# A change to a kernel

A Trainium2 kernel in raw Bass. Each change is traced through the code before it is run; then its result is given, and at the end why.

## The inputs

The reference program's inputs, by name, type and shape:

~~~text
x: float32 [8, 512, 256]
ctx_1024: float32 [8, 1024, 256]
mask_BxSxS2_bk0: bool [8, 512, 1024]
L0_xattn_w_q: float32 [256, 256]
L0_xattn_w_k: float32 [256, 256]
L0_xattn_w_v: float32 [256, 256]
L0_xattn_w_o: float32 [256, 256]
L0_ffn_w_router: float32 [256]
L0_ffn_W_qkv: float32 [768, 256]
L0_ffn_W_out: float32 [256, 256]
L0_ffn_g1: float32 [256]
L0_ffn_g2: float32 [256]
L0_ffn_W1: float32 [682, 256]
L0_ffn_W2: float32 [682, 256]
L0_ffn_W3: float32 [256, 682]
~~~

## The kernel

This version passes the check below. Parts that the changes do not touch are left out, as marked.

~~~python
from contextlib import ExitStack
import concourse.bass as bass
from concourse import mybir
P = 128
B = 8
S = 512
SK = 1024
D = 256
H = 16
HD = D // H
KC = D // P
QT = S // P
KT = SK // P
M2 = 2
H8 = H // M2
G = 4
HG = H // G
# ... lines 18 to 23 left out
ROW_MASK = NPAIR * HD
ROW_MAX = ROW_MASK + 1
ROWS = ROW_MAX + 3
CAP = 128
DFF = 682
FT = 6
# ... lines 30 to 40 left out
def take(eng, sem, n=1):
    eng.wait_ge(sem, n)
    eng.sem_inc(sem, -n)
def program(nc, io, out):
    dram = lambda name, shape, dt: nc.dram_tensor(name, shape, dt, kind="Internal").ap()
    ks_dram = dram("ks_scratch", (B, M2, ROWS, H8, SK), BF16)
    qs_dram = dram("qs_scratch", (B, M2, ROWS, H8, S), BF16)
    v_dram = dram("v_scratch", (B, SK, D), F32)
    mask_dram = dram("mask_scratch", (B, S, SK), BF16)
    with ExitStack() as top:
        sb = lambda name, shape, dt=F32: top.enter_context(nc.sbuf_tensor(name, shape, dt))
        bank = [top.enter_context(nc.psum_tensor(f"bank{i}", [P, 512], F32)) for i in range(4, 8)]
# ... lines 53 to 60 left out
def project_phase(nc, top, io, ks_dram, qs_dram, v_dram, banks, ident, flags, flags_i):
    with ExitStack() as ctx:
        sb = lambda name, shape, dt=F32: ctx.enter_context(nc.sbuf_tensor(name, shape, dt))
        sem = lambda name: top.enter_context(nc.semaphore(name))
        wq, wk, wv = (sb(n, [P, KC, D]) for n in ("wq_sb", "wk_sb", "wv_sb"))
        x_sb = [sb(f"x_in{i}", [P, QT, D]) for i in range(2)]
# ... lines 67 to 132 left out
            def load(b, i):
                take(sp, x_free)
                sp.dma_start(x_sb[i][:], io["x"][b].rearrange("(t p) d -> p t d", p=P)).then_inc(x_in[i], 16)
                take(sp, mask_free)
                sp.dma_start(mask_u8[i][:], io["mask"][b].rearrange("(t p) k -> p t k", p=P)).then_inc(mask_in[i], 16)
                take(sp, ctx_free)
                sp.dma_start(ctx_sb[i][:], io["ctxT"][b].rearrange("(c p) k -> p c k", p=P)).then_inc(ctx_in[i], 16)
            def store(b):
                for m in range(M2):
                    take(sp, parts_ready[m], 3)
                    for parts, dst, runs in ((parts_q[m], qs_dram, Q_RUNS), (parts_k[m], ks_dram, K_RUNS)):
                        blocks = dst[b, m, 0:ROW_MASK].rearrange("(r d) h k -> (d h) r k", d=HD)
                        for j, r0, n, step in runs:
                            src = parts[:, j, :].unsqueeze(1)
                            sp.dma_start(blocks[:, r0:r0 + (n - 1) * step + 1:step, :],
                                         src.broadcast_to([P, n, src.shape[2]])).then_inc(parts_stored[m], 16)
                take(sp, v_sb_ready)
                sp.dma_start(v_dram[b].rearrange("(t p) n -> p t n", p=P), v_sb[:]).then_inc(v_stored, 16)
                take(sp, rows_ready)
                for m in range(M2):
                    sp.dma_start(ks_dram[b, m, ROW_MASK], k_row[0:1, :].unsqueeze(1).broadcast_to([1, H8, SK])
                                 ).then_inc(rows_stored, 16)
                    sp.dma_start(qs_dram[b, m, ROW_MASK], nf_row[0:1, :].unsqueeze(1).broadcast_to([1, H8, S])
                                 ).then_inc(rows_stored, 16)
# ... lines 157 to 314 left out
        def _(pe):
# ... lines 316 to 320 left out
            with pe.Fori(0, B // 2) as bb:
                for i in range(2):
# ... lines 323 to 351 left out
                    for n in range(2):
                        dst = use_bank(f"c{n}")
# ... lines 354 to 367 left out
            nc.tensor.transpose(banks[7][0:1, 0:B * M2], bound[:], ident[0:B * M2, 0:B * M2]).then_inc(bound_t_ready, 1)
def maximum_phase(nc, top, io, ks_dram, qs_dram, mask_dram, pair_bank, bank, ident, flags_i):
    with ExitStack() as ctx:
        sb = lambda name, shape, dt=F32: ctx.enter_context(nc.sbuf_tensor(name, shape, dt))
        sem = lambda name: top.enter_context(nc.semaphore(name))
        ks = sb("max_ks", [P, H8, SK], BF16)
        qs = sb("max_qs", [P, H8, S], BF16)
        mask_u8 = sb("max_mask_in", [P, QT, SK], U8)
        mask_bf = sb("max_mask_bf", [P, QT, SK], BF16)
        mask_fix = sb("max_mask_fix", [P, QT, SK], BF16)
# ... lines 378 to 382 left out
        parts = sb("max_parts", [H8, 3, S], BF16)
# ... lines 384 to 392 left out
        def _(sp):
            general = sp.value_load(flags_i[0:1, 0:1], min_val=0, max_val=1)
            with sp.If(general == 1):
                with sp.Fori(0, B) as b:
                    sp.dma_start(mask_u8[:], io["mask"][b].rearrange("(t p) k -> p t k", p=P)).then_inc(mask_in, 16)
                    take(sp, mask_done)
                    sp.dma_start(mask_dram[b].rearrange("(t p) k -> p t k", p=P), mask_fix[:]).then_inc(mask_stored, 16)
                    for m in range(M2):
                        sp.dma_start(ks[0:ROW_MAX], ks_dram[b, m, 0:ROW_MAX]).then_inc(qk_in, 16)
                        sp.dma_start(qs[0:ROW_MAX], qs_dram[b, m, 0:ROW_MAX]).then_inc(qk_in, 16)
# ... lines 403 to 408 left out
        def _(dve):
            general = dve.value_load(flags_i[0:1, 0:1], min_val=0, max_val=1)
            with dve.If(general == 1):
                nc.vector.tensor_scalar(lower[:], ident[:], -BIG, None, ALU.mult).then_inc(lower_ready, 1)
                dve.sem_inc(s_read[0], 1)
                dve.sem_inc(s_read[1], 1)
                with dve.Fori(0, B) as b:
# ... lines 416 to 425 left out
                    dve.sem_inc(mask_ready, 1)
# ... lines 427 to 445 left out
        def _(pe):
            general = pe.value_load(flags_i[0:1, 0:1], min_val=0, max_val=1)
# ... lines 448 to 468 left out
def main_phase(nc, top, io, out, ks_dram, qs_dram, v_dram, mask_dram, pair_bank, bank, ident, flags_i):
    o_bank, misc = bank[0:2], bank[2:4]
    with ExitStack() as ctx:
        sb = lambda name, shape, dt=F32: ctx.enter_context(nc.sbuf_tensor(name, shape, dt))
        sem = lambda name: top.enter_context(nc.semaphore(name))
        ks = sb("ks", [P, G, HG, SK], BF16)
        qs = sb("qs", [P, G, HG, S], BF16)
        v_in_sb = [sb(f"v_in_sb{i}", [P, KT, HG * HD]) for i in range(2)]
        va = sb("va", [P, KT, G, HG, 32])
        probs = [sb(f"probs{i}", [P, HG, S]) for i in range(2)]
        mask_fix = sb("mask_fix", [P, QT, SK], BF16)
# ... lines 480 to 482 left out
        o_t = sb("o_t", [P, G, S])
        wo = sb("wo", [P, G, D])
        wqkv = sb("wqkv", [P, KC, 3 * D])
        wout = sb("wout", [P, KC, D])
        w1, w2 = (sb(n, [P, KC, FT * P]) for n in ("w1", "w2"))
        w3 = sb("w3", [P, FT, D])
        wr_b, g1_b, g2_b = (sb(n, [P, D]) for n in ("wr_b", "g1_b", "g2_b"))
        iota_r = sb("iota_r", [P, CAP])
        before = sb("before", [P, QT, S], BF16)
# ... lines 492 to 500 stand in the diff
        veps = sb("veps2", [P, QT])
# ... lines 502 to 516 stand in the diff
        k_block = sb("k_block", [P, M2, H8, CAP])
        p_t = k_block[:].rearrange("p m h k -> p (m h) k")
        sc = sb("sc", [P, H, CAP])
        s_max = sb("s_max", [P, H])
        s_den = sb("s_den", [P, H])
        o_s = sb("o_s", [P, D])
# ... lines 523 to 529 stand in the diff
        rows_set, group_in = sem("rows_set"), [sem(f"group_in{g}") for g in range(G)]
        group_free, v_in, v_in_free = sem("group_free"), [sem(f"v_in{i}") for i in range(2)], sem("v_in_free")
        va_ready, va_free = sem("va_ready"), sem("va_free")
        maskfix_in, maskfix_free = sem("maskfix_in"), sem("maskfix_free")
        s_ready, s_read = [sem(f"s_ready{i}") for i in range(2)], [sem(f"s_read{i}") for i in range(2)]
        o_ready, o_free, ot_ready, ot_free = sem("o_ready"), sem("o_free"), sem("ot_ready"), sem("ot_free")
        misc_free = [sem(f"misc_free{i}") for i in range(2)]
# ... lines 537 to 543 stand in the diff
        qv_ready, k_ready, qv_sb, kb_ready = sem("qv_ready"), sem("k_ready"), sem("qv_sb"), sem("kb_ready")
# ... lines 545 to 550 stand in the diff
        out_ready, out_stored = sem("out_ready"), sem("out_stored")
        block = ctx.enter_context(nc.Block())
        N_W = 4 + 1 + 1 + 1 + 1 + 2 + 3
        @block.sync
        def _(sp):
            general = sp.value_load(flags_i[0:1, 0:1], min_val=0, max_val=1)
            take(sp, w_zero)
            wo_rows = io["woT"].rearrange("(g j d) n -> j d g n", g=G, j=HG)
            for j in range(HG):
                sp.dma_start(wo[32 * j:32 * j + HD], wo_rows[j]).then_inc(w_in, 16)
            sp.dma_start(wqkv[:], io["wqkvT"].rearrange("(c p) n -> p c n", p=P)).then_inc(w_in, 16)
            sp.dma_start(wout[:], io["woutT"].rearrange("(c p) n -> p c n", p=P)).then_inc(w_in, 16)
            sp.dma_start(w1[:, :, 0:DFF], io["w1T"].rearrange("(c p) n -> p c n", p=P)).then_inc(w_in, 16)
            sp.dma_start(w2[:, :, 0:DFF], io["w2T"].rearrange("(c p) n -> p c n", p=P)).then_inc(w_in, 16)
            full = DFF // P
            sp.dma_start(w3[:, 0:full], io["w3T"][0:full * P].rearrange("(c p) n -> p c n", p=P)).then_inc(w_in, 16)
            sp.dma_start(w3[0:DFF - full * P, full], io["w3T"][full * P:DFF]).then_inc(w_in, 16)
# ... lines 568 to 598 stand in the diff
            nc.gpsimd.memset(wo[:], 0.0)
            for t in (w1, w2, w3):
                nc.gpsimd.memset(t[:], 0.0)
            pool.drain().then_inc(w_zero, 1)
            nc.gpsimd.memset(ks[ROW_MASK:ROWS], 1.0)
# ... lines 604 to 612 left out
            for t in range(QT):
                nc.gpsimd.affine_select(out=before[:, t], in_=before[:, t], compare_op=ALU.is_gt, fill=0.0,
                                        base=t * P, pattern=[[-1, S]], channel_multiplier=1)
            nc.gpsimd.affine_select(out=block_of[:], in_=block_of[:], compare_op=ALU.is_ge, fill=0.0,
                                    base=0, pattern=[[-HD, H8]], channel_multiplier=1)
            nc.gpsimd.affine_select(out=causal[:], in_=causal[:], compare_op=ALU.is_ge, fill=-1e30,
                                    base=0, pattern=[[-1, CAP]], channel_multiplier=1)
            pool.drain()
            nc.gpsimd.affine_select(out=block_of[:], in_=block_of[:], compare_op=ALU.is_gt, fill=0.0,
                                    base=HD, pattern=[[HD, H8]], channel_multiplier=-1)
            pool.drain().then_inc(consts, 1)
            def spread_v(g):
                take(pool, v_in[g % 2], 16)
                take(pool, va_free)
                nc.gpsimd.tensor_copy(va[:, :, g, :, 0:HD], v_in_sb[g % 2][:].rearrange("p t (h d) -> p t h d", h=HG)
                                      ).then_inc(va_ready, 1)
                pool.drain().then_inc(v_in_free, 1)
            def rms(col):
                take(pool, ms_ready)
                nc.gpsimd.tensor_scalar(ms[:, col + 1:col + 2], ms[:, col:col + 1], 1.0 / D, RMS_EPS, ALU.mult, ALU.add)
# ... lines 633 to 662 stand in the diff
                take(act, s_ready[pr])
                nc.scalar.activation(probs[s % 2][:, 2 * pr:2 * pr + 2, :], pair_bank[pr][:], ACT.Exp,
                                     scale=HD ** -0.5).then_inc(s_read[pr], 1)
# ... lines 666 to 673 stand in the diff
                                     ).then_inc(misc_free[1], 1)
# ... lines 675 to 682 stand in the diff
                nc.scalar.activation(sc[:], sc[:], ACT.Exp, scale=HD ** -0.5).then_inc(p_ready, 1)
                act.drain().then_inc(den_ready, 1)
            elif stage.startswith("pT"):
                n = int(stage[2])
                take(act, pT_ready)
                nc.scalar.activation(p_t[:, 4 * n:4 * n + 4, :], misc[n % 2][:].rearrange("p (h k) -> p h k", h=4), ACT.Copy
                                     ).then_inc(misc_free[n % 2], 1)
                if n == 3:
# ... lines 691 to 715 stand in the diff
            dve.sem_inc(group_free, 1)
            dve.sem_inc(va_free, 1)
            nc.vector.tensor_copy(o_sb[:], o_bank[g % 2][:]).then_inc(o_free, 1)
            dve.drain()
            nc.vector.transpose(den[:], o_sb[:])
            dve.drain()
            nc.vector.reciprocal(inv[:], den[:].rearrange("p (c r) -> p c r", r=32)[:, :, HD])
            dve.drain()
            nc.vector.tensor_copy(den[:].rearrange("p (c r) -> p c r", r=32), inv[:].unsqueeze(2).broadcast_to([P, S // 32, 32]))
            dve.drain()
            nc.vector.transpose(den2[:], den[:])
            dve.drain()
            if g == 0:
# ... lines 729 to 735 stand in the diff
            dve.drain()
            if stage == "x1":
# ... lines 738 to 748 stand in the diff
                for t in range(QT):
                    nc.vector.bn_aggr(mv[:, t], stats[:, t])
                dve.drain().then_inc(var2_ready, 1)
            elif stage == "y":
                take(dve, rstd2_ready)
                for t in range(QT):
                    nc.vector.tensor_scalar(y[:, t], x1[:, t], mv[:, t, 0:1], rstd[:, t:t + 1], ALU.subtract, ALU.mult)
                dve.drain().then_inc(y_ready, 1)
                for t in range(QT):
                    nc.vector.scalar_tensor_tensor(out=prod[:], in0=y[:, t], scalar=1.0, in1=wr_b[:], op0=ALU.mult,
                                                   op1=ALU.mult, accum_out=score[:, t:t + 1])
# ... lines 760 to 776 stand in the diff
                nc.vector.tensor_copy(x_sel[:], misc[1][:, 0:D]).then_inc(misc_free[1], 1)
                dve.drain()
                square_sum(dve, x_sel[:], 0)
                take(dve, rms_ready)
                nc.vector.scalar_tensor_tensor(out=hid[:], in0=x_sel[:], scalar=ms[:, 0:1], in1=g1_b[:],
                                               op0=ALU.mult, op1=ALU.mult).then_inc(hid_ready, 1)
# ... lines 783 to 792 stand in the diff
                    take(dve, sc_ready)
                    nc.vector.tensor_tensor(sc[:, 4 * n:4 * n + 4], misc[n % 2][:].rearrange("p (h k) -> p h k", h=4),
                                            causal[:].unsqueeze(1).broadcast_to([P, 4, CAP]), ALU.add
                                            ).then_inc(misc_free[n % 2], 1)
# ... lines 797 to 799 left out
                nc.vector.tensor_tensor(sc[:], sc[:], s_max[:].unsqueeze(2).broadcast_to([P, H, CAP]), ALU.subtract
                                        ).then_inc(scm_ready, 1)
            elif stage == "sum":
                take(dve, den_ready)
# ... lines 804 to 810 stand in the diff
                                        misc[0][:, 0:D].rearrange("p (h d) -> p h d", h=H),
                                        s_den[:].unsqueeze(2).broadcast_to([P, H, HD]), ALU.mult
                                        ).then_inc(misc_free[0], 1)
                dve.drain().then_inc(os_ready, 1)
            elif stage == "hid2":
# ... lines 816 to 859 stand in the diff
            dve.sem_inc(maskfix_free, 1)
            dve.sem_inc(group_free, G)
            dve.sem_inc(va_free, G)
            dve.sem_inc(v_in_free, 2)
            dve.sem_inc(o_free, 2)
            dve.sem_inc(ot_free, 1)
# ... lines 866 to 886 stand in the diff
                take(pe, group_in[g], 32)
            for pr in range(2):
                if s > 0:
                    take(pe, s_read[pr])
# ... lines 891 to 899 left out
                last.then_inc(s_ready[pr], 1)
        def values(pe, s):
# ... lines 902 to 905 left out
            for j in range(HG):
                last = nc.tensor.matmul(o_bank[g % 2][32 * j:32 * j + 32], va[:, t, g, j], probs[s % 2][:, j],
# ... lines 908 to 924 stand in the diff
                pe.sem_inc(maskfix_free, 1)
            values(pe, G * KT - 1)
        def transposes(dst, srcs):
            for n, src in enumerate(srcs):
                last = nc.tensor.transpose(dst[:, n * P:(n + 1) * P], src, ident[:])
            return last
        def product(dst, pairs):
            for n, (a, c) in enumerate(pairs):
# ... lines 933 to 972 stand in the diff
                m = int(stage[2])
                if m == 0:
# ... lines 975 to 980 left out
            elif stage in ("pT0", "pT1"):
                m = int(stage[2])
                if m == 0:
                    take(pe, p_ready)
                for e in range(2):
# ... lines 986 to 1052 stand in the diff
    from concourse import mybir
    from concourse.bass_utils import run_bass_kernel_spmd
    c = np.ascontiguousarray
# ... lines 1056 to 1076 left out
    io = {n: nc.dram_tensor(f"in_{n}", v.shape, mybir.dt.from_np(v.dtype), kind="ExternalInput").ap()
# ... lines 1078 to 1082 left out
~~~

## The check

Each version is built for the chip and then run in the instruction-level simulator with its race detector on. The run must end, and the outputs must be finite and agree with the reference within bounds. A version can fail by a data race, a semaphore race, a deadlock, NaN or inf, wrong values, a read of memory that it has not written, or a refusal by the build. The simulator fills memory that was never written with NaN and refuses most reads of bytes that still belong to an earlier tile.

## Change 1, to the kernel above

~~~diff
--- before.py
+++ after.py
@@ -492,9 +492,9 @@
         block_of = sb("block_of2", [P, H8])
         causal = sb("causal", [P, CAP])
         neg_half = sb("neg_half2", [P, QT])
-        x_sb = sb("x_sb", [P, QT, D])
         x1 = sb("x1", [P, QT, D])
         y = sb("y", [P, QT, D])
+        base = sb("base", [P, QT, D])
         out_sb = sb("out_sb", [P, QT, D])
         stats = sb("stats2", [P, QT, 6])
         mv = sb("mv2", [P, QT, 2])
@@ -502,15 +502,16 @@
         rstd = sb("rstd2", [P, QT])
         prod = sb("prod", [P, D])
         score = sb("score", [P, QT])
+        all_scores = sb("all_scores", [P, S])
         ties = sb("ties", [P, S])
-        ahead = sb("ahead", [P, S])
         rank = sb("rank", [P, QT])
         sel = sb("sel", [P, QT, CAP])
         sel_t = sb("sel_t", [P, S])
         x_sel = sb("x_sel", [P, D])
-        square = sb("square", [P, D])
+        x_keep = sb("x_keep", [P, D])
         ms = sb("ms", [P, 4])
         hid = sb("hid", [P, D])
+        hid2 = sb("hid2", [P, D])
         hid_t = sb("hid_t", [P, KC, CAP])
         q_t = sb("q_t", [P, KC, CAP])
         v_s = sb("v_s", [P, D])
@@ -523,7 +524,8 @@
         os_t = sb("os_t", [P, KC, CAP])
         att = sb("att", [P, D])
         r1 = sb("r1", [P, D])
-        sig = sb("sig", [P, 3 * P])
+        sig = [sb(f"sig{r}", [P, 3 * P]) for r in range(2)]
+        up = [sb(f"up{r}", [P, 3 * P]) for r in range(2)]
         gate = sb("gate", [P, FT, P])
         delta = sb("delta", [P, D])
         w_zero, w_in, consts, lower_set = sem("w_zero"), sem("w2_in"), sem("consts"), sem("lower_set")
@@ -537,7 +539,7 @@
         xres_in, xres_free = sem("xres_in"), sem("xres_free")
         wo_ready, var2_ready, rstd2_ready, y_ready = sem("wo_ready"), sem("var2_ready"), sem("rstd2_ready"), sem("y_ready")
         score_ready, spread_ready, sel_ready = sem("score_ready"), sem("spread_ready"), sem("sel_ready")
-        base_ready = sem("base_ready")
+        base_ready, base_free, all_ready = sem("base_ready"), sem("base_free"), sem("all_ready")
         gather_ready, selT_ready, selT_sb = sem("gather_ready"), sem("selT_ready"), sem("selT_sb")
         ms_ready, rms_ready, hid_ready, hidT_ready, hidT_sb = (
             sem("ms_ready"), sem("rms_ready"), sem("hid_ready"), sem("hidT_ready"), sem("hidT_sb"))
@@ -545,6 +547,7 @@
         sc_ready, scm_ready, p_ready, den_ready = sem("sc_ready"), sem("scm_ready"), sem("p_ready"), sem("p_sum")
         pT_ready, pT_sb, pv_ready, os_ready = sem("pT_ready"), sem("pT_sb"), sem("pv_ready"), sem("os_ready")
         osT_ready, osT_sb, att_ready = sem("osT_ready"), sem("osT_sb"), sem("att_ready")
+        hid2_ready, hid2T_ready, hid2T_sb = sem("hid2_ready"), sem("hid2T_ready"), sem("hid2T_sb")
         u_ready, w_ready, sig_ready, sig_used, gate_ready = (
             sem("u_ready"), sem("w_ready"), sem("sig_ready"), sem("sig_used"), sem("gate_ready"))
         ff_ready, delta_ready, scat_ready = sem("ff_ready"), sem("delta_ready"), sem("scat_ready")
@@ -568,31 +571,39 @@
             for dst, name in ((wr_b, "w_router"), (g1_b, "g1"), (g2_b, "g2")):
                 sp.dma_start(dst[:], io[name].partition_broadcast(P)).then_inc(w_in, 16)
             take(sp, rows_set)
-            def load(b):
-                for g in range(G):
-                    m, h0 = g // (G // M2), (g % (G // M2)) * HG
-                    take(sp, group_free)
-                    sp.dma_start(ks[0:ROW_MAX, g], ks_dram[b, m, 0:ROW_MAX, h0:h0 + HG, :]).then_inc(group_in[g], 16)
-                    sp.dma_start(qs[0:ROWS, g], qs_dram[b, m, :, h0:h0 + HG, :]).then_inc(group_in[g], 16)
-                    if g == G - 1:
-                        with sp.If(general == 1):
-                            take(sp, maskfix_free)
-                            sp.dma_start(mask_fix[:], mask_dram[b].rearrange("(t p) k -> p t k", p=P)).then_inc(maskfix_in, 16)
-                    take(sp, v_in_free)
-                    src = v_dram[b].rearrange("(t p) n -> p t n", p=P)[:, :, g * HG * HD:(g + 1) * HG * HD]
-                    sp.dma_start(v_in_sb[g % 2][:], src).then_inc(v_in[g % 2], 16)
+            def load_group(b, g):
+                m, h0 = g // (G // M2), (g % (G // M2)) * HG
+                take(sp, group_free)
+                sp.dma_start(ks[0:ROW_MAX, g], ks_dram[b, m, 0:ROW_MAX, h0:h0 + HG, :]).then_inc(group_in[g], 16)
+                sp.dma_start(qs[0:ROWS, g], qs_dram[b, m, :, h0:h0 + HG, :]).then_inc(group_in[g], 16)
+                if g == G - 1:
+                    with sp.If(general == 1):
+                        take(sp, maskfix_free)
+                        sp.dma_start(mask_fix[:], mask_dram[b].rearrange("(t p) k -> p t k", p=P)).then_inc(maskfix_in, 16)
+                take(sp, v_in_free)
+                src = v_dram[b].rearrange("(t p) n -> p t n", p=P)[:, :, g * HG * HD:(g + 1) * HG * HD]
+                sp.dma_start(v_in_sb[g % 2][:], src).then_inc(v_in[g % 2], 16)
+            def load_x(b):
                 take(sp, xres_free)
-                sp.dma_start(x_sb[:], io["x"][b].rearrange("(t p) d -> p t d", p=P)).then_inc(xres_in, 16)
+                sp.dma_start(x1[:], io["x"][b].rearrange("(t p) d -> p t d", p=P)).then_inc(xres_in, 16)
             def store(b):
                 take(sp, out_ready)
                 sp.dma_start(out[b].rearrange("(t p) d -> p t d", p=P), out_sb[:]).then_inc(out_stored, 16)
-            load(0)
-            load(1)
-            with sp.Fori(2, B) as b:
-                load(b)
+            for g in range(G):
+                load_group(0, g)
+            for b in range(2):
+                load_x(b)
+                for g in range(G):
+                    load_group(b + 1, g)
+            with sp.Fori(2, B - 1) as b:
+                load_x(b)
+                for g in range(G - 1):
+                    load_group(b + 1, g)
                 store(b - 2)
-            store(B - 2)
-            store(B - 1)
+                load_group(b + 1, G - 1)
+            load_x(B - 1)
+            for b in range(B - 3, B):
+                store(b)
             sp.wait_ge(out_stored, 16)
         @block.gpsimd
         def _(pool):
@@ -633,30 +644,40 @@
                 pool.drain()
                 nc.gpsimd.tensor_tensor(ms[:, col:col + 1], ms[:, col + 1:col + 2], neg_half[:, 0:1], ALU.pow
                                         ).then_inc(rms_ready, 1)
-            def norm_and_base():
+            def norm():
                 take(pool, var2_ready)
                 nc.gpsimd.tensor_scalar(veps[:], mv[:, :, 1], LN_EPS, None, ALU.add)
                 pool.drain()
                 nc.gpsimd.tensor_tensor(rstd[:], veps[:], neg_half[:], ALU.pow).then_inc(rstd2_ready, 1)
+            def make_base():
                 take(pool, y_ready)
-                nc.gpsimd.tensor_tensor(x1[:], x1[:], y[:], ALU.add).then_inc(base_ready, 1)
-            def batch(last):
-                norm_and_base()
-                spread_v(1)
+                take(pool, base_free)
+                nc.gpsimd.tensor_tensor(base[:], x1[:], y[:], ALU.add).then_inc(base_ready, 1)
+                pool.drain().then_inc(xres_free, 1)
+            def batch(first, last):
+                norm()
+                spread_v(3)
                 rms(0)
-                spread_v(2)
-                spread_v(3)
-                rms(2)
+                if not first:
+                    rms(2)
                 if not last:
                     spread_v(0)
+                    spread_v(1)
+                make_base()
+                if not last:
+                    spread_v(2)
             for g in range(G):
                 spread_v(g)
-            spread_v(0)
-            with pool.Fori(1, B - 1) as b:
-                batch(last=False)
-            batch(last=True)
-            norm_and_base()
+            for g in range(G - 1):
+                spread_v(g)
+            batch(first=True, last=False)
+            with pool.Fori(2, B - 1) as b:
+                batch(first=False, last=False)
+            batch(first=False, last=True)
+            norm()
             rms(0)
+            rms(2)
+            make_base()
             rms(2)
         def act_step(act, s):
             for pr in range(2):
@@ -666,8 +687,17 @@
         def act_ffn(act, stage):
             if stage == "selT":
                 take(act, selT_ready)
-                nc.scalar.activation(sel_t[:], misc[0][:], ACT.Copy).then_inc(misc_free[0], 1)
+                nc.scalar.activation(sel_t[:], misc[1][:], ACT.Copy).then_inc(misc_free[1], 1)
                 act.drain().then_inc(selT_sb, 1)
+            elif stage == "spread":
+                take(act, spread_ready)
+                nc.scalar.activation(all_scores[:], misc[1][:], ACT.Copy).then_inc(misc_free[1], 1)
+                act.drain().then_inc(all_ready, 1)
+            elif stage == "hid2T":
+                take(act, hid2T_ready)
+                nc.scalar.activation(hid_t[:], misc[1][:, 0:KC * CAP].rearrange("p (c k) -> p c k", c=KC), ACT.Copy
+                                     ).then_inc(misc_free[1], 1)
+                act.drain().then_inc(hid2T_sb, 1)
             elif stage == "hidT":
                 take(act, hidT_ready)
                 nc.scalar.activation(hid_t[:], misc[1][:, 0:KC * CAP].rearrange("p (c k) -> p c k", c=KC), ACT.Copy
@@ -675,8 +705,8 @@
                 act.drain().then_inc(hidT_sb, 1)
             elif stage == "qv":
                 take(act, qv_ready)
-                nc.scalar.activation(q_t[:], misc[0][:, 0:KC * CAP].rearrange("p (c k) -> p c k", c=KC), ACT.Copy)
-                nc.scalar.activation(v_s[:], misc[0][:, D:2 * D], ACT.Copy).then_inc(misc_free[0], 1)
+                nc.scalar.activation(q_t[:], misc[1][:, 0:KC * CAP].rearrange("p (c k) -> p c k", c=KC), ACT.Copy)
+                nc.scalar.activation(v_s[:], misc[1][:, D:2 * D], ACT.Copy).then_inc(misc_free[1], 1)
                 act.drain().then_inc(qv_sb, 1)
             elif stage == "exp":
                 take(act, scm_ready)
@@ -691,25 +721,38 @@
                     act.drain().then_inc(pT_sb, 1)
             elif stage == "osT":
                 take(act, osT_ready)
-                nc.scalar.activation(os_t[:], misc[1][:, 0:KC * CAP].rearrange("p (c k) -> p c k", c=KC), ACT.Copy
-                                     ).then_inc(misc_free[1], 1)
+                nc.scalar.activation(os_t[:], misc[0][:, 0:KC * CAP].rearrange("p (c k) -> p c k", c=KC), ACT.Copy
+                                     ).then_inc(misc_free[0], 1)
                 act.drain().then_inc(osT_sb, 1)
-            elif stage == "sig":
+            elif stage in ("u0", "u1"):
+                r = int(stage[1])
                 take(act, u_ready)
                 take(act, sig_used)
-                nc.scalar.activation(sig[:], misc[0][:, 0:3 * P], ACT.Exp, scale=-1.0).then_inc(sig_ready, 1)
+                nc.scalar.activation(sig[r][:], misc[0][:, 0:3 * P], ACT.Exp, scale=-1.0)
+                nc.scalar.activation(up[r][:], misc[0][:, 0:3 * P], ACT.Copy).then_inc(misc_free[0], 1)
+            elif stage in ("w0", "w1"):
+                r = int(stage[1])
+                take(act, w_ready)
+                nc.scalar.activation(gate[:, 3 * r:3 * r + 3], misc[1][:, 0:3 * P].rearrange("p (f k) -> p f k", f=3),
+                                     ACT.Copy).then_inc(misc_free[1], 1)
+                act.drain().then_inc(sig_ready, 1)
         @block.scalar
         def _(act):
-            for s in range(G * KT):
-                act_step(act, s)
-            with act.Fori(1, B) as b:
+            def batch(parts):
                 for s in range(G * KT):
                     act_step(act, s)
-                    for stage, at in ACT_SLOT:
-                        if at == s:
+                    for part, stage, at in ACT_SLOT:
+                        if at == s and part in parts:
                             act_ffn(act, stage)
-            for stage, at in ACT_SLOT:
+            batch("")
+            batch("A")
+            with act.Fori(2, B) as b:
+                batch("AB")
+            for part, stage, at in ACT_SLOT:
                 act_ffn(act, stage)
+            for part, stage, at in ACT_SLOT:
+                if part == "B":
+                    act_ffn(act, stage)
         def group_end(dve, g):
             dve.drain()
             take(dve, o_ready)
@@ -729,7 +772,7 @@
                 take(dve, ot_free)
             nc.vector.tensor_tensor(o_t[:, g], o_sb[:], den2[:], ALU.mult).then_inc(ot_ready, 1)
         def square_sum(dve, src, col):
-            nc.vector.scalar_tensor_tensor(out=square[:], in0=src, scalar=1.0, in1=src, op0=ALU.mult, op1=ALU.mult,
+            nc.vector.scalar_tensor_tensor(out=prod[:], in0=src, scalar=1.0, in1=src, op0=ALU.mult, op1=ALU.mult,
                                            accum_out=ms[:, col:col + 1])
             dve.drain().then_inc(ms_ready, 1)
         def dve_ffn(dve, stage):
@@ -738,11 +781,11 @@
                 take(dve, xres_in, 16)
                 for pr in range(2):
                     take(dve, wo_ready)
-                    nc.vector.tensor_tensor(x1[:, 2 * pr:2 * pr + 2], x_sb[:, 2 * pr:2 * pr + 2],
+                    nc.vector.tensor_tensor(x1[:, 2 * pr:2 * pr + 2], x1[:, 2 * pr:2 * pr + 2],
                                             misc[pr][:].rearrange("p (t d) -> p t d", t=2), ALU.add
                                             ).then_inc(misc_free[pr], 1)
-                dve.drain().then_inc(xres_free, 1)
                 dve.sem_inc(ot_free, 1)
+                dve.drain()
                 for t in range(QT):
                     nc.vector.bn_stats(stats[:, t], x1[:, t])
                 dve.drain()
@@ -760,17 +803,16 @@
                     dve.drain()
                 dve.drain().then_inc(score_ready, 1)
             elif stage == "rank":
-                take(dve, spread_ready)
+                take(dve, all_ready)
                 for t in range(QT):
-                    nc.vector.scalar_tensor_tensor(out=ties[:], in0=misc[0][:], scalar=score[:, t:t + 1],
+                    nc.vector.scalar_tensor_tensor(out=ties[:], in0=all_scores[:], scalar=score[:, t:t + 1],
                                                    in1=before[:, t], op0=ALU.is_equal, op1=ALU.mult)
                     dve.drain()
-                    last = nc.vector.scalar_tensor_tensor(out=ahead[:], in0=misc[0][:], scalar=score[:, t:t + 1],
+                    last = nc.vector.scalar_tensor_tensor(out=ties[:], in0=all_scores[:], scalar=score[:, t:t + 1],
                                                           in1=ties[:], op0=ALU.is_gt, op1=ALU.add,
                                                           accum_out=rank[:, t:t + 1])
                     dve.drain()
                     nc.vector.tensor_scalar(sel[:, t], iota_r[:], rank[:, t:t + 1], None, ALU.is_equal)
-                dve.drain().then_inc(misc_free[0], 1)
                 dve.drain().then_inc(sel_ready, 1)
             elif stage == "hid":
                 take(dve, gather_ready)
@@ -783,10 +825,10 @@
             elif stage == "k_block":
                 take(dve, k_ready)
                 for m in range(M2):
-                    src = misc[1][:, m * CAP:(m + 1) * CAP]
+                    src = misc[0][:, m * CAP:(m + 1) * CAP]
                     last = nc.vector.tensor_tensor(k_block[:, m], src.unsqueeze(1).broadcast_to([P, H8, CAP]),
                                                    block_of[:].unsqueeze(2).broadcast_to([P, H8, CAP]), ALU.mult)
-                last.then_inc(misc_free[1], 1)
+                last.then_inc(misc_free[0], 1)
                 dve.drain().then_inc(kb_ready, 1)
             elif stage == "softmax":
                 for n in range(4):
@@ -804,7 +846,7 @@
                 nc.vector.tensor_reduce(s_max[:], sc[:], op=ALU.add, axis=AX.X)
                 dve.drain()
                 nc.vector.reciprocal(s_den[:], s_max[:])
-                dve.drain()
+                nc.vector.tensor_copy(x_keep[:], x_sel[:])
             elif stage == "os":
                 take(dve, pv_ready)
                 nc.vector.tensor_tensor(o_s[:].rearrange("p (h d) -> p h d", h=H),
@@ -816,44 +858,39 @@
                 take(dve, att_ready)
                 nc.vector.tensor_copy(att[:], misc[0][:, 0:D]).then_inc(misc_free[0], 1)
                 dve.drain()
-                nc.vector.tensor_tensor(r1[:], x_sel[:], att[:], ALU.add)
+                nc.vector.tensor_tensor(r1[:], x_keep[:], att[:], ALU.add)
                 dve.drain()
                 square_sum(dve, r1[:], 2)
                 take(dve, rms_ready)
-                nc.vector.scalar_tensor_tensor(out=hid[:], in0=r1[:], scalar=ms[:, 2:3], in1=g2_b[:],
-                                               op0=ALU.mult, op1=ALU.mult).then_inc(hid_ready, 1)
-            elif stage == "gate":
+                nc.vector.scalar_tensor_tensor(out=hid2[:], in0=r1[:], scalar=ms[:, 2:3], in1=g2_b[:],
+                                               op0=ALU.mult, op1=ALU.mult).then_inc(hid2_ready, 1)
+            elif stage in ("gate0", "gate1"):
+                r = int(stage[4])
                 take(dve, sig_ready)
-                nc.vector.tensor_scalar(sig[:], sig[:], 1.0, None, ALU.add)
+                nc.vector.tensor_scalar(sig[r][:], sig[r][:], 1.0, None, ALU.add)
+                half = gate[:, 3 * r:3 * r + 3]
+                nc.vector.tensor_tensor(half, half, up[r][:].rearrange("p (f k) -> p f k", f=3), ALU.mult)
                 dve.drain()
-                nc.vector.reciprocal(sig[:], sig[:])
+                nc.vector.reciprocal(sig[r][:], sig[r][:])
                 dve.drain()
-                nc.vector.tensor_tensor(sig[:], sig[:], misc[0][:, 0:3 * P], ALU.mult).then_inc(misc_free[0], 1)
-                take(dve, w_ready)
-                dve.drain()
-                yield_half = gate_half[0]
-                nc.vector.tensor_tensor(gate[:, 3 * yield_half:3 * yield_half + 3],
-                                        sig[:].rearrange("p (f k) -> p f k", f=3),
-                                        misc[1][:, 0:3 * P].rearrange("p (f k) -> p f k", f=3), ALU.mult
-                                        ).then_inc(misc_free[1], 1)
+                nc.vector.tensor_tensor(half, half, sig[r][:].rearrange("p (f k) -> p f k", f=3), ALU.mult
+                                        ).then_inc(gate_ready, 1)
                 dve.drain().then_inc(sig_used, 1)
-                gate_half[0] = 1 - yield_half
-                if yield_half == 1:
-                    dve.drain().then_inc(gate_ready, 1)
             elif stage == "delta":
                 take(dve, ff_ready)
                 nc.vector.tensor_tensor(delta[:], att[:], misc[0][:, 0:D], ALU.add).then_inc(misc_free[0], 1)
                 dve.drain().then_inc(delta_ready, 1)
+            elif stage == "base":
+                take(dve, base_ready)
             elif stage == "out":
-                take(dve, base_ready)
                 take(dve, out_stored, 16)
-                for pr in range(2):
+                for pr in (1, 0):
                     take(dve, scat_ready)
-                    nc.vector.tensor_tensor(out_sb[:, 2 * pr:2 * pr + 2], x1[:, 2 * pr:2 * pr + 2],
+                    nc.vector.tensor_tensor(out_sb[:, 2 * pr:2 * pr + 2], base[:, 2 * pr:2 * pr + 2],
                                             misc[pr][:].rearrange("p (t d) -> p t d", t=2), ALU.add
                                             ).then_inc(misc_free[pr], 1)
                 dve.drain().then_inc(out_ready, 1)
-        gate_half = [0]
+                dve.sem_inc(base_free, 1)
         @block.vector
         def _(dve):
             nc.vector.tensor_scalar(lower[:], ident[:], -BIG, None, ALU.mult)
@@ -866,21 +903,24 @@
             dve.sem_inc(misc_free[0], 1)
             dve.sem_inc(misc_free[1], 1)
             dve.sem_inc(xres_free, 1)
-            dve.sem_inc(sig_used, 1)
+            dve.sem_inc(sig_used, 2)
+            dve.sem_inc(base_free, 1)
             dve.sem_inc(out_stored, 16)
             take(dve, consts)
             dve.drain().then_inc(lower_set, 1)
-            for g in range(G):
-                group_end(dve, g)
-            with dve.Fori(1, B) as b:
-                for stage in DVE_ORDER:
-                    if isinstance(stage, int):
-                        group_end(dve, stage)
-                    else:
+            def batch(parts, attention=True):
+                for part, stage in DVE_ORDER:
+                    if part == "group":
+                        if attention:
+                            group_end(dve, stage)
+                    elif part in parts:
                         dve_ffn(dve, stage)
-            for stage in DVE_ORDER:
-                if not isinstance(stage, int):
-                    dve_ffn(dve, stage)
+            batch("")
+            batch("A")
+            with dve.Fori(2, B) as b:
+                batch("AB")
+            batch("AB", attention=False)
+            batch("B", attention=False)
         def scores(pe, s, general):
             g, t = s // KT, s % KT
             if t == 0:
@@ -908,17 +948,16 @@
                                         start=(t == 0), stop=(t == KT - 1))
             if t == KT - 1:
                 last.then_inc(o_ready, 1)
-        def pe_attention(pe, with_ffn, general):
+        def pe_attention(pe, parts, general):
             if general:
                 take(pe, maskfix_in, 16)
             for s in range(G * KT):
                 scores(pe, s, general)
                 if s > 0:
                     values(pe, s - 1)
-                if with_ffn:
-                    for stage, at in PE_SLOT:
-                        if at == s:
-                            pe_ffn(pe, stage)
+                for part, stage, at in PE_SLOT:
+                    if at == s and part in parts:
+                        pe_ffn(pe, stage)
             take(pe, s_read[0])
             take(pe, s_read[1])
             if general:
@@ -933,40 +972,47 @@
                 last = nc.tensor.matmul(dst, a, c, start=(n == 0), stop=(n == len(pairs) - 1))
             return last
         def pe_ffn(pe, stage):
-            if stage == "wo":
-                take(pe, ot_ready, G)
-                for pr in range(2):
+            if stage.startswith("wo") and stage != "wout":
+                t = int(stage[2])
+                pr, e = t // 2, t % 2
+                if t == 0:
+                    take(pe, ot_ready, G)
+                if e == 0:
                     take(pe, misc_free[pr])
-                    for e in range(2):
-                        t = 2 * pr + e
-                        last = product(misc[pr][:, e * D:(e + 1) * D],
-                                       [(o_t[:, g, t * P:(t + 1) * P], wo[:, g]) for g in range(G)])
+                last = product(misc[pr][:, e * D:(e + 1) * D], [(o_t[:, g, t * P:(t + 1) * P], wo[:, g]) for g in range(G)])
+                if e == 1:
                     last.then_inc(wo_ready, 1)
             elif stage == "spread":
                 take(pe, score_ready)
-                take(pe, misc_free[0])
-                transposes(misc[0], [score[:, t:t + 1].broadcast_to([P, P]) for t in range(QT)]).then_inc(spread_ready, 1)
+                take(pe, misc_free[1])
+                transposes(misc[1], [score[:, t:t + 1].broadcast_to([P, P]) for t in range(QT)]).then_inc(spread_ready, 1)
             elif stage == "gather":
                 take(pe, sel_ready)
                 take(pe, misc_free[1])
                 product(misc[1][:, 0:D], [(sel[:, t], y[:, t]) for t in range(QT)]).then_inc(gather_ready, 1)
-                take(pe, misc_free[0])
-                transposes(misc[0], [sel[:, t] for t in range(QT)]).then_inc(selT_ready, 1)
+            elif stage == "selT":
+                take(pe, misc_free[1])
+                transposes(misc[1], [sel[:, t] for t in range(QT)]).then_inc(selT_ready, 1)
+            elif stage == "hid2T":
+                take(pe, hid2_ready)
+                take(pe, misc_free[1])
+                transposes(misc[1], [hid2[:, c * P:(c + 1) * P] for c in range(KC)]).then_inc(hid2T_ready, 1)
             elif stage == "hidT":
                 take(pe, hid_ready)
                 take(pe, misc_free[1])
                 transposes(misc[1], [hid[:, c * P:(c + 1) * P] for c in range(KC)]).then_inc(hidT_ready, 1)
-            elif stage == "qkv":
+            elif stage == "qv":
                 take(pe, hidT_sb)
+                take(pe, misc_free[1])
+                for n in range(2):
+                    product(misc[1][:, n * CAP:(n + 1) * CAP],
+                            [(wqkv[:, c, n * P:(n + 1) * P], hid_t[:, c]) for c in range(KC)])
+                product(misc[1][:, D:2 * D], [(hid_t[:, c], wqkv[:, c, 2 * D:3 * D]) for c in range(KC)]
+                        ).then_inc(qv_ready, 1)
+            elif stage == "k":
                 take(pe, misc_free[0])
                 for n in range(2):
-                    product(misc[0][:, n * CAP:(n + 1) * CAP],
-                            [(wqkv[:, c, n * P:(n + 1) * P], hid_t[:, c]) for c in range(KC)])
-                product(misc[0][:, D:2 * D], [(hid_t[:, c], wqkv[:, c, 2 * D:3 * D]) for c in range(KC)]
-                        ).then_inc(qv_ready, 1)
-                take(pe, misc_free[1])
-                for n in range(2):
-                    last = product(misc[1][:, n * CAP:(n + 1) * CAP],
+                    last = product(misc[0][:, n * CAP:(n + 1) * CAP],
                                    [(wqkv[:, c, D + n * P:D + (n + 1) * P], hid_t[:, c]) for c in range(KC)])
                 last.then_inc(k_ready, 1)
             elif stage in ("sc0", "sc1"):
@@ -986,67 +1032,84 @@
                     take(pe, misc_free[e])
                     h0 = 8 * m + 4 * e
                     transposes(misc[e], [sc[:, h] for h in range(h0, h0 + 4)]).then_inc(pT_ready, 1)
-            elif stage == "pv":
-                take(pe, pT_sb)
-                take(pe, misc_free[0])
-                for h in range(H):
+            elif stage in ("pv0", "pv1"):
+                m = int(stage[2])
+                if m == 0:
+                    take(pe, pT_sb)
+                    take(pe, misc_free[0])
+                for h in range(H8 * m, H8 * m + H8):
                     last = nc.tensor.matmul(misc[0][:, h * HD:(h + 1) * HD], p_t[:, h], v_s[:, h * HD:(h + 1) * HD],
                                             start=True, stop=True)
-                last.then_inc(pv_ready, 1)
+                if m == 1:
+                    last.then_inc(pv_ready, 1)
             elif stage == "osT":
                 take(pe, os_ready)
-                take(pe, misc_free[1])
-                transposes(misc[1], [o_s[:, c * P:(c + 1) * P] for c in range(KC)]).then_inc(osT_ready, 1)
+                take(pe, misc_free[0])
+                transposes(misc[0], [o_s[:, c * P:(c + 1) * P] for c in range(KC)]).then_inc(osT_ready, 1)
             elif stage == "wout":
                 take(pe, osT_sb)
                 take(pe, misc_free[0])
                 product(misc[0][:, 0:D], [(os_t[:, c], wout[:, c]) for c in range(KC)]).then_inc(att_ready, 1)
-            elif stage in ("up0", "up1"):
-                r = int(stage[2])
+            elif stage in ("u0", "u1", "w0", "w1"):
+                r = int(stage[1])
+                if stage == "u0":
+                    take(pe, hid2T_sb)
+                w, i, ready = (w1, 0, u_ready) if stage[0] == "u" else (w2, 1, w_ready)
+                take(pe, misc_free[i])
+                for f in range(3):
+                    last = product(misc[i][:, f * P:(f + 1) * P],
+                                   [(w[:, c, (3 * r + f) * P:(3 * r + f + 1) * P], hid_t[:, c]) for c in range(KC)])
+                last.then_inc(ready, 1)
+            elif stage in ("down0", "down1"):
+                r = int(stage[4])
+                take(pe, gate_ready)
                 if r == 0:
-                    take(pe, hidT_sb)
-                for w, dst, free, ready in ((w1, misc[0], misc_free[0], u_ready), (w2, misc[1], misc_free[1], w_ready)):
-                    take(pe, free)
-                    for f in range(3):
-                        last = product(dst[:, f * P:(f + 1) * P],
-                                       [(w[:, c, (3 * r + f) * P:(3 * r + f + 1) * P], hid_t[:, c]) for c in range(KC)])
-                    last.then_inc(ready, 1)
-            elif stage == "down":
-                take(pe, gate_ready)
-                take(pe, misc_free[0])
-                product(misc[0][:, 0:D], [(gate[:, f], w3[:, f]) for f in range(FT)]).then_inc(ff_ready, 1)
-            elif stage == "scatter":
-                take(pe, delta_ready)
-                take(pe, selT_sb)
-                for pr in range(2):
-                    take(pe, misc_free[pr])
-                    for e in range(2):
-                        t = 2 * pr + e
-                        last = nc.tensor.matmul(misc[pr][:, e * D:(e + 1) * D], sel_t[:, t * P:(t + 1) * P], delta[:],
-                                                start=True, stop=True)
-                    last.then_inc(scat_ready, 1)
+                    take(pe, misc_free[0])
+                for f in range(3 * r, 3 * r + 3):
+                    last = nc.tensor.matmul(misc[0][:, 0:D], gate[:, f], w3[:, f], start=(f == 0), stop=(f == FT - 1))
+                if r == 1:
+                    last.then_inc(ff_ready, 1)
+            elif stage in ("scat1", "scat0"):
+                pr = int(stage[4])
+                if pr == 1:
+                    take(pe, delta_ready)
+                    take(pe, selT_sb)
+                take(pe, misc_free[pr])
+                for e in range(2):
+                    t = 2 * pr + e
+                    last = nc.tensor.matmul(misc[pr][:, e * D:(e + 1) * D], sel_t[:, t * P:(t + 1) * P], delta[:],
+                                            start=True, stop=True)
+                last.then_inc(scat_ready, 1)
         @block.tensor
         def _(pe):
             in_general = pe.value_load(flags_i[0:1, 0:1], min_val=0, max_val=1)
             pe.wait_ge(w_in, 16 * N_W)
             take(pe, lower_set)
             def batches(general):
-                pe_attention(pe, False, general)
-                with pe.Fori(1, B) as b:
-                    pe_attention(pe, True, general)
+                pe_attention(pe, "", general)
+                pe_attention(pe, "A", general)
+                with pe.Fori(2, B) as b:
+                    pe_attention(pe, "AB", general)
             with pe.If(in_general == 1):
                 batches(True)
             with pe.Else():
                 batches(False)
-            for stage, at in PE_SLOT:
+            for part, stage, at in PE_SLOT:
                 pe_ffn(pe, stage)
-PE_SLOT = [("wo", 0), ("spread", 4), ("gather", 8), ("hidT", 10), ("qkv", 12), ("sc0", 14), ("sc1", 15),
-           ("pT0", 20), ("pT1", 21), ("pv", 22), ("osT", 23), ("wout", 24), ("hidT", 26), ("up0", 27), ("up1", 29),
-           ("down", 30), ("scatter", 31)]
-ACT_SLOT = [("selT", 9), ("hidT", 11), ("qv", 13), ("exp", 19), ("pT0", 20), ("pT1", 20), ("pT2", 21), ("pT3", 21),
-            ("osT", 23), ("hidT", 26), ("sig", 27), ("sig", 29)]
-DVE_ORDER = ["x1", "y", "rank", 0, "hid", "k_block", "softmax", 1, "sum", "os", "hid2", 2,
-             "gate", "gate", "delta", "out", 3]
+            for part, stage, at in PE_SLOT:
+                if part == "B":
+                    pe_ffn(pe, stage)
+PE_SLOT = [("A", "wo0", 2), ("A", "wo1", 3), ("A", "wo2", 4), ("A", "wo3", 5), ("B", "pv0", 6), ("B", "pv1", 7),
+           ("B", "selT", 8), ("A", "spread", 9), ("B", "osT", 9), ("A", "gather", 13), ("B", "wout", 14),
+           ("A", "hidT", 15), ("A", "qv", 16), ("A", "k", 17), ("B", "hid2T", 18), ("B", "u0", 19), ("B", "w0", 20),
+           ("B", "u1", 21), ("B", "w1", 22), ("A", "sc0", 23), ("A", "sc1", 24), ("B", "down0", 25), ("B", "down1", 26),
+           ("B", "scat1", 28), ("B", "scat0", 29), ("A", "pT0", 30), ("A", "pT1", 31)]
+ACT_SLOT = [("B", "selT", 8), ("A", "spread", 9), ("B", "osT", 9), ("A", "hidT", 15), ("A", "qv", 17),
+            ("B", "hid2T", 18), ("B", "u0", 19), ("B", "w0", 20), ("B", "u1", 21), ("B", "w1", 22), ("A", "exp", 27),
+            ("A", "pT0", 30), ("A", "pT1", 30), ("A", "pT2", 31), ("A", "pT3", 31)]
+DVE_ORDER = [("B", "base"), ("A", "x1"), ("A", "y"), ("B", "os"), ("A", "rank"), ("A", "hid"), ("group", 0),
+             ("B", "hid2"), ("A", "k_block"), ("group", 1), ("B", "gate0"), ("B", "gate1"), ("A", "softmax"),
+             ("B", "delta"), ("group", 2), ("B", "out"), ("A", "sum"), ("group", 3)]
 def kernel(**inputs):
     import numpy as np
     import concourse.bacc as bacc
~~~

### Trace

1. Hunks in order.
- SBUF names: `x_sb`, `ahead` and `square` go; `base` [P,QT,D], `all_scores`, `x_keep`, `hid2`, and two copies each of `sig` and `up` arrive.
- Semaphores: `base_free`, `all_ready`, `hid2_ready`, `hid2T_ready` and `hid2T_sb` arrive.
- SP: `load` is split into `load_group(b, g)` and `load_x(b)`; x now lands in `x1`; the stores are delayed.
- Pool: `norm_and_base` is split into `norm` and `make_base`; the order of `spread_v`, `rms` and `make_base` changes; `xres_free` is now incremented here.
- ACT: new stages `spread`, `hid2T`, `u0/u1` and `w0/w1`; banks move for `selT`, `qv` and `osT`.
- DVE: x1 in place, rank from `all_scores`, `x_keep` in `sum`, gate halves, a separate `base` stage, `out` reading `base`.
- DVE setup: `sig_used` 2 and `base_free` 1; `xres_free` stays at 1.
- PE: stages are split and tagged A or B; A handles the previous batch, B the one before that.

2. Batch counts. DVE runs `batch("")`, `batch("A")`, six trips of "AB", then "AB" and "B" without attention. A runs 1+6+1 = 8 times and B runs 6+1+1 = 8. PE and ACT have the same shape: all slots, then the B slots. On Pool, `batch` runs once first, five times in `Fori(2, B - 1)` and once last, with a tail: 8 `norm`, 8 `rms(0)`, 8 `make_base`, and `rms(2)` 0+5+1+2 = 8. The counts agree.

3. Does the misc bank handoff close? Bank 0 in PE order: wo0/wo1, pv, osT, wout, k, u0, u1, sc, down, scat0, pT. Bank 1: wo2/wo3, selT, spread, gather, hidT, qv, hid2T, w0, w1, sc, scat1, pT. Each use takes `misc_free[i]` once, and one reader returns it: DVE x1, os, hid2, k_block, softmax, delta, hid and out; ACT the rest. The four heads-groups of `sc` and `pT` alternate as before. The `take` lines inside `sc0/sc1` are left out, so that pair is not checked here.

4. Does the second activation in `u0` release the bank too early? `sig[r]` and `up[r]` both read `misc[0]`, and only the second increments. The Trainium skill's PSUM page calls the ScalarE queue strict FIFO, and the second activation is the later reader. The data for DVE comes through `act.drain().then_inc(sig_ready, 1)` in `w0`. `sig_used` starts at 2; u0 and u1 take both, and gate0 then gate1 return them in that order, so the next `u0` follows the release of half 0. This closes.

5. Buffers carried from A to B. `sel` is read by `selT` at slot 8, and the next `rank` writes it after `all_ready`, which follows PE `spread` at slot 9, later on PE. `p_t` aliases `k_block`; `os` takes `pv_ready` before `k_block` writes. `hid_t` is rewritten by ACT `hid2T` after `hid2T_ready`, which follows PE `k`. `x_keep` is copied in `sum`, after `hid2` has read the older value. `gate` is rewritten after `w_ready`, later on PE than the previous `down1`.

6. `sum` lost its drain after `nc.vector.reciprocal(s_den[:], s_max[:])`. With attention, `group_end` 3 starts with `dve.drain()`. At the tail, `batch("AB", attention=False)` ends with `sum`, and `batch("B", attention=False)` goes to `base` and `os`, which reads `s_den`. Between them stand a `tensor_copy` and the `dve.drain()` that opens every stage of `dve_ffn`, here `base` and `os`; `pv_ready` does not depend on the reciprocal. The skill's Vector page requires a semaphore for a same-engine read after a write in general, while measuring that an intervening op removes the stale read. Here the drains that open `base` and `os` order the read, so no race report is expected from it.

7. x credits. `xres_free` is set once by `dve.sem_inc(xres_free, 1)`. The DVE increment in x1 is removed; the increment in the loop is now `pool.drain().then_inc(xres_free, 1)` at the end of `make_base`. SP `load_x(0)` takes the initial 1, leaving 0. `load_x(1)` therefore needs `make_base` of batch 0.

8. SP order: groups (0,0..3), `load_x(0)`, groups (1,0..3), `load_x(1)`, groups (2,0..3). Until `load_x(1)` passes, `v_in[0]` has been fed by (0,0), (0,2), (1,0), (1,2): four loads. `v_in[1]` also has four.

9. Pool order: `spread_v` 0..3 (batch 0), then `for g in range(G - 1)` 0..2 (batch 1), then `batch(first=True, last=False)`: `norm()`, `spread_v(3)` (batch 1), `rms(0)`, then `spread_v(0)`, `spread_v(1)`, and only then `make_base()`. Uses of `v_in[0]` before the `spread_v(0)` in `batch`: batch 0 g0 and g2, batch 1 g0 and g2, four. That `spread_v(0)` is the fifth, `take(pool, v_in[0], 16)`, and needs load (2,0).

10. Can another path feed either semaphore? Load (2,0) stands behind `take(sp, xres_free)` in `load_x(1)` on the same SP stream. `xres_free` waits for `make_base`, which stands behind the fifth take on the same Pool stream. DVE setup prints one increment of `xres_free`, and no printed ACT or PE line touches it. The cycle is SP `load_x(1)` → Pool `make_base(0)` → Pool `spread_v(0)` of batch 2 → SP `load_group(2, 0)` → SP `load_x(1)`.

11. Is the cycle reached? Pool `norm()` needs `var2_ready` from DVE x1 of batch 0, fed by x(0) and `wo_ready`. PE reaches slots 2..5 of its second attention pass with K, Q and V of batch 1 loaded. `rms(0)` needs DVE `hid` of batch 0: y, `spread` on PE at slot 9, ACT, rank, `gather` at slot 13. Groups 0..3 of batch 1 are loaded and spread, and their `va_free` credits come from batch 0's `group_end` calls. Score pairs continue without a group_end until `o_bank` is reused. `o_free` starts at 2 and batch 0's group ends return its uses, so batch 1 groups 0 and 1 can run while DVE is still before `group_end(0)`. Pool therefore arrives at `spread_v(0)` and stops. Later, DVE's x1 of batch 1 waits on `xres_in` for ever.

12. Does steady state differ? On trip b, SP has `load_x(b)` before `load_group(b + 1, 0)`, and Pool has `spread_v(0)` before `make_base`; the same inversion holds each trip. It depends on no timing or flag.

13. Space: x_sb to base and ahead to all_scores balance, as does square to x_keep; `hid2` adds 1 KiB and sig/up add 4.5 KiB, about 5.5 KiB a partition. The total cannot be formed from the printed lines, so a small build risk remains.

14. Ranking: the SP/Pool cycle on `xres_free` and `v_in[0]` is certain and met while batch 0's A part runs. The drain dropped after the write of `s_den` leaves no race, since `dve_ffn` drains at the start of every stage. The forecast is that the run stops with SP and Pool waiting on each other.

Verdict before the run: it deadlocks (chance of passing: 3 in 100).

### Result

The version deadlocked.

~~~text
DeadlockException: Deadlock detected!
simulate(): machine quiescent with 5 timeline(s) still parked — deadlock:
  Core 0: PL waits for SP, SP waits for PL.
  The program has branches, so an instruction said to be still to come may never run.
  Core 0: PL is stuck at I-2196 (EventSemaphore, just before kernel.py:638): v_in0 (Sem175) is 0 and must be >= 16. SP I-1956 (DMACopy, kernel.py:585) would add 16, but comes 6 instructions after I-1948, where SP is stuck; 3 more instructions would add to it.
  Core 0: SP is stuck at I-1948 (EventSemaphore, just before kernel.py:588): xres_free (Sem193) is 0 and must be >= 1. PL I-2212 (Drain, just before kernel.py:638) would add 1, but comes 11 instructions after I-2196, where PL is stuck; 3 more instructions would add to it.
  Core 0: PE is stuck at I-7815 (EventSemaphore, just before kernel.py:933): group_in0 (Sem170) is 0 and must be >= 32. SP I-1952 (DMACopy, kernel.py:577) would add 16, but comes 3 instructions after I-1948, where SP is stuck; 3 more instructions would add to it.
  Core 0: ACT is stuck at I-2746 (EventSemaphore, just before kernel.py:685): s_ready0 (Sem182) is 0 and must be >= 1. PE I-7817 (Matmult, kernel.py:933) would add 1, but comes 2 instructions after I-7815, where PE is stuck; 31 more instructions would add to it.
  Core 0: DVE is stuck at I-3354 (EventSemaphore): base_ready (Sem201) is 0 and must be >= 1. PL I-2211 (TensorTensor, kernel.py:655) would add 1, but comes 10 instructions after I-2196, where PL is stuck; 3 more instructions would add to it.
~~~

## Trying a fix

Steps 7 to 10 found it: Pool at I-2196 lacks `v_in0` 16 from SP I-1956, behind SP's `xres_free` wait at I-1948, which needs Pool I-2212. Running `make_base()` before the next batch's spreads breaks this; `sum` also gets its drain back.

~~~diff
--- before.py
+++ after.py
@@ -661,9 +661,8 @@
                 if not first:
                     rms(2)
+                make_base()
                 if not last:
                     spread_v(0)
                     spread_v(1)
-                make_base()
-                if not last:
                     spread_v(2)
             for g in range(G):
@@ -848,4 +847,5 @@
                 nc.vector.reciprocal(s_den[:], s_max[:])
                 nc.vector.tensor_copy(x_keep[:], x_sel[:])
+                dve.drain()
             elif stage == "os":
                 take(dve, pv_ready)
~~~

`make_base` itself takes only `y_ready` and `base_free`, with `norm`, `spread_v(3)` and the `rms` calls still ahead of it on Pool; `base_free` starts at 1 and later comes from `out`, after group 2, whose values were spread a trip earlier. `xres_free` then lets SP reach the loads the spreads need. Counts and space are unchanged. B stages have not run yet, so a race or value fault hidden there is the main risk; the traced handoffs argue against one. Chance of passing: 84 in 100.

The patched version passed the check.

The pass confirms that moving `make_base()` ahead of the next batch's spreads ends the wait cycle (not run on a chip). This cures the fault. `spread_v(0)` and `spread_v(1)` now stand behind the wait for `base_free`, but their loads already stood behind an SP `load_x` that needs the credit of the same `make_base()`, so the patch gives up no order that could have run. Issuing the loads of groups 0 and 1 ahead of `load_x(b)` on SP is another place to break the cycle. The added `dve.drain()` was not tested alone: the `dve.drain()` that opens every stage of `dve_ffn` already orders the `s_den` read in the tail, and elsewhere `group_end` drains too.

## Why change 1 failed

The deciding rule comes from the code: each stream takes its waits in program order, so two credits, each queued behind the wait for the other, can never arrive. Before the change DVE returned the x credit in "x1", ahead of any Pool work on the base, and SP issued all four groups of a batch before that batch's x, as it still does. The change moved the credit to the end of `make_base`, and put spreads whose loads need that credit ahead of it on Pool. A chip would hang too: the Trainium skill's page on debugging hangs lists unsatisfiable semaphore waits as a cause (not run).

The trace in hindsight. Steps 7 to 10 decided it, and the recount agrees with them. Step 11 is false in "DVE's x1 of batch 1 waits on `xres_in` for ever": DVE parks earlier, in the "base" stage, which precedes "x1" in `DVE_ORDER`. Its claim that Pool reaches the fifth take is confirmed. Step 6's point about `s_den` is decided by the code, since `base` and `os` each open with `dve.drain()`; the failing run never reached the tail, and the patched version has the drain in `sum` back. Step 13's space doubt is settled, since the failing version got past the build. Step 3 left the `take` lines inside `sc0/sc1` unseen; the pass of the patched version settles them for the checker.

To carry over. When a buffer's release moves to another engine's stream, list that stream's earlier waits and check that the loads feeding them are not queued behind the wait for that release. Count takes against issued loads over the first two or three batches.
